# A change to a kernel

A Trainium2 kernel in raw Bass. Each change is traced through the code before it is run; then its result is given, and at the end why.

## The inputs

From the reference program:

~~~python
kernel_name = 'mk_macaron_d1_jaxref_r8_90f061'
~~~

The reference program's inputs, by name, type and shape:

~~~text
L0_attn_x: float32 [8, 1024, 128]
L0_attn_W_in: float32 [128, 772]
L0_attn_conv_w: float32 [512, 4]
L0_attn_conv_b: float32 [512]
L0_attn_dt_bias: float32 [4]
L0_attn_A_log: float32 [4]
L0_attn_D: float32 [4]
L0_attn_norm_w: float32 [256]
L0_attn_W_out: float32 [256, 128]
L0_ffn_router_w: float32 [8, 128]
L0_ffn_w_gate: float32 [8, 128, 256]
L0_ffn_w_up: float32 [8, 128, 256]
L0_ffn_w_down: float32 [8, 256, 128]
~~~

## The kernel

This version passes the check below. Parts that the changes do not touch are left out, as marked.

~~~python
import concourse.bass as bass
from concourse import mybir
from contextlib import ExitStack
P = 128
D = 128
BATCH, SEQ = 8, 1024
N = BATCH * SEQ
# ... lines 8 to 14 stand in the diff
HEADS, HD = 4, 64
STATE = 128
CONV = INNER + 2 * STATE
CH = CONV // P
CONV_K = 4
ZW = INNER + HEADS
CT = SEQ // P
# ... lines 22 to 27 stand in the diff
i32 = mybir.dt.int32
ALU = mybir.AluOpType
# ... lines 30 to 32 left out
class Group:
    def __init__(self, index, first, tiles, pair, x_home, y_home):
        self.index, self.first, self.tiles, self.pair = index, first, tiles, pair
        self.x_home, self.y_home = x_home, y_home
        self.end = first + tiles
        self.pairs = tiles + SPARE
        self.pair_end = pair + self.pairs
def groups_of(sizes, x_homes, y_homes):
    out, first, pair = [], 0, 0
    for i, (n, x_home, y_home) in enumerate(zip(sizes, x_homes, y_homes)):
# ... lines 43 to 52 stand in the diff
class Chain:
    def __init__(self, eng, sem, base=0):
        self.eng, self.sem, self.base, self.n = eng, sem, base, 0
    def __call__(self, ins):
        ins.then_inc(self.sem, 1)
        self.n += 1
        self.eng.wait_ge(self.sem, self.base + self.n)
def bc(ap, shape):
    return ap.broadcast_to(shape)
def need(eng, sem, count):
    if count > 0:
        eng.wait_ge(sem, count)
def build(nc, io, out):
    ctx = ExitStack()
    with ctx:
        def sb(name, shape, dt=fp32):
            return ctx.enter_context(nc.sbuf_tensor(name, shape, dt))
        def sem(name):
            return ctx.enter_context(nc.semaphore(name))
        b_x = ctx.enter_context(nc.psum_tensor("bank0", [P, 512], fp32))
        b_r = ctx.enter_context(nc.psum_tensor("bank1", [P, 512], fp32))
        b_gu = [ctx.enter_context(nc.psum_tensor(f"banks{2 + 2 * i}", [P, 1024], fp32)) for i in range(2)]
        b_h = ctx.enter_context(nc.psum_tensor("bank6", [P, 512], fp32))
        b_dn = ctx.enter_context(nc.psum_tensor("bank7", [P, 512], fp32))
# ... lines 77 to 83 left out
        after = sb("after", [P, P])
        ones = sb("ones", [P, P])
        rank8 = sb("rank8", [P, E])
        earlier8 = sb("earlier8", [P, E, E])
# ... lines 88 to 94 stand in the diff
        conv_b = sb("conv_b", [P, CH])
        w_out = sb("w_out", [P, 2, D])
        dt_bias = sb("dt_bias", [P, HEADS])
        neg_a = sb("neg_a", [P, HEADS])
# ... lines 99 to 103 left out
        xd_dram = [nc.dram_tensor(f"x_dispatched{h}", ((2 * (n + SPARE) - 1) * P, D), fp32, kind="Internal").ap()
                   for h, n in enumerate(X_HOMES)]
        yd_dram = [nc.dram_tensor(f"y_dispatched{h}", ((2 * (n + SPARE) - 1) * P, D), fp32, kind="Internal").ap()
# ... lines 107 to 117 left out
        class Norms:
# ... lines 119 to 123 left out
            def __init__(self):
                self.st = sb("ln_stats", [P, CT, 6])
                self.mv = sb("ln_moments", [P, CT, 2])
                self.var = sb("ln_var", [P, CT])
                self.tmp = sb("ln_newton", [P, CT])
                self.rstd = sb("ln_rstd", [P, CT])
                self.shift = sb("ln_shift", [P, CT])
                self.more = sb("ln_rstd_and_one", [P, CT])
            def stats(self, chain, t):
                chain(nc.vector.bn_stats(self.st[:, t % CT, :], x_sb[:, t, :]))
# ... lines 134 to 137 left out
            def aggregate(self, chain):
                for c in range(CT):
                    last = nc.vector.bn_aggr(self.mv[:, c, :], self.st[:, c, :])
                chain(last)
            def first_guess(self, dve, chain, b):
                chain(nc.vector.tensor_scalar(self.var[:], self.mv[:, :, 1], LN_EPS, None, ALU.add))
                if b:
                    dve.wait_ge(self.s_plus, 2 * b)
                guess(chain, self.rstd[:], self.var[:])
                refine(chain, self.rstd[:], self.var[:], self.tmp[:], 1)
            def refined(self, chain):
                refine(chain, self.rstd[:], self.var[:], self.tmp[:], 2)
                chain(nc.vector.tensor_scalar(self.more[:], self.rstd[:], 1.0, None, ALU.add))
                nc.vector.scalar_tensor_tensor(out=self.shift[:], in0=self.mv[:, :, 0], scalar=-1.0, in1=self.rstd[:],
                                               op0=ALU.mult, op1=ALU.mult).then_inc(self.s_factors, 1)
# ... lines 153 to 169 left out
            def __init__(self):
                self.xT = [sb("xT_high", [D, 4 + SEQ], f32r), sb("xT_low", [D, 4 + SEQ], f32r)]
                self.s_tr = sem("m_turned")
                self.s_xh = sem("m_xT_high")
                self.s_xl = sem("m_xT_low")
                self.s_pad = sem("m_pad")
# ... lines 176 to 192 left out
        class MixerWeights:
            STEPS = CONV_K + 2
            def __init__(self, tb):
                self.w_in = tb("w_in", [D, ZW + CONV])
                self.cw = tb("conv_w_rows", [D, CONV_K, CONV])
                self.scaled = tb("w_scaled", [D, CONV])
                self.norm_w = tb("norm_w", [P, 2])
                self.s_in = sem("mixer_weights_in")
                self.s_a_in = sem("mixer_a_in")
                self.s_a = sem("mixer_a_exp")
                self.s_al = sem("mixer_a_clamped")
                self.s_chain = sem("mixer_weights_chain")
            def load(self, act, n):
                to, of = ((self.w_in[:], io["W_in"]), (self.cw[:], io["conv_wT"].partition_broadcast(P)),
# ... lines 207 to 209 left out
                act.dma_start(to, of).then_inc(self.s_in, 16)
# ... lines 211 to 234 left out
                nc.scalar.activation(neg_a[:], neg_a[:], ACT.Exp).then_inc(self.s_a, 1)
            def negate_a(self, dve, c):
# ... lines 237 to 243 stand in the diff
                self.s_const = sem("constants_made")
                self.s_zero = sem("zeros_made")
                self.s_raw = [sem(f"raw_loaded{e}") for e in range(E)]
                self.s_high = sem("weights_high")
                self.s_split = sem("weights_split")
                self.s_wst = sem("weights_stored")
                self.s_fill = [sem(f"filled{n}") for n in range(len(self.FILLS))]
            def load_x(self, sp, b):
                sp.dma_start(x_sb[:, CT * b:CT * b + CT, :],
                             io["x"][b * SEQ:(b + 1) * SEQ, :].rearrange("(t p) d -> p t d", p=P)).then_inc(self.s_x[b], 16)
            def load_raw(self, sp, e):
# ... lines 255 to 261 stand in the diff
                eng.wait_ge(self.s_zero, 1)
                at = first * P
                for n, r in (((end - first) // 4 * 4, 4), ((end - first) % 4, (end - first) % 4)):
                    if n:
                        to = xd_dram[home][at:at + n * P, :].rearrange("(j p r) d -> p j (r d)", p=P, r=r)
                        eng.dma_start(to, bc(zeros[:, 0:r * D].unsqueeze(1), list(to.shape))).then_inc(self.s_fill[part], 16)
                        at += n * P
            def wait_filled(self, eng, part):
                _, first, end = self.FILLS[part]
                eng.wait_ge(self.s_fill[part], 16 * (((end - first) // 4 > 0) + ((end - first) % 4 > 0)))
# ... lines 272 to 287 stand in the diff
                sp.dma_start(w_dram[e * P:(e + 1) * P, :], w_res[:, e, :].bitcast(fp32)).then_inc(self.s_wst, 16)
            def pool(self, pool):
# ... lines 290 to 296 left out
                down = dict(pattern=[[-1, P]], base=0, channel_multiplier=1)
# ... lines 298 to 308 left out
                pool.sem_inc(self.s_const, 1)
        gate = sb("gate", [P, 2, TILES])
# ... lines 311 to 325 stand in the diff
            s_both = sem("both_added")
            def __init__(self, tb, layer, groups):
                self.shift = TILES * layer
                self.rows = [yd_dram[g.y_home][0:(2 * g.pairs - 1) * P, :] for g in groups for _ in range(g.tiles)]
# ... lines 330 to 336 stand in the diff
                if t >= 2:
                    pool.wait_ge(self.s_back[(n - 2) % 4], 32 * ((n - 2) // 4 + 1))
                for k in range(2):
# ... lines 340 to 347 stand in the diff
                y = self.y_in[n % 4]
                nc.vector.scalar_tensor_tensor(out=x_sb[:, t, :], in0=y[0][:], scalar=gate[:, 0, t:t + 1],
                                               in1=x_sb[:, t, :], op0=ALU.mult, op1=ALU.add).then_inc(self.s_one, 1)
                dve.wait_ge(self.s_one, n + 1)
                nc.vector.scalar_tensor_tensor(out=x_sb[:, t, :], in0=y[1][:], scalar=gate[:, 1, t:t + 1],
                                               in1=x_sb[:, t, :], op0=ALU.mult, op1=ALU.add).then_inc(self.s_both, 1)
        class Router:
            def __init__(self, tag, tb, groups, best=None):
# ... lines 356 to 396 left out
            def stats(self, dve, c, tiles, first):
                for t in tiles:
                    last = nc.vector.bn_stats(self.st[:, t - first, :], x_sb[:, t, :])
                c(last)
# ... lines 401 to 405 left out
            def aggregate(self, c, s):
                for j in range(s.start, s.stop):
                    last = nc.vector.bn_aggr(self.mv[:, j, :], self.st[:, j, :])
                c(last)
            def first_guess(self, dve, c, first, s):
                c(nc.vector.tensor_scalar(self.var[:, s], self.mv[:, s, 1], LN_EPS, None, ALU.add))
                need(dve, self.s_xn, first // 2)
                guess(c, self.rstd[:, s], self.var[:, s])
                refine(c, self.rstd[:, s], self.var[:, s], self.newton[:, s], 1)
            def refined(self, dve, c, s):
                refine(c, self.rstd[:, s], self.var[:, s], self.newton[:, s], 2)
                self.shifts(dve, s)
# ... lines 418 to 502 left out
            def bases(self, dve, c, g, ps):
                n = g.tiles
                full = [P, n, E]
                at = self.at[:, 0:n, :]
                c(nc.vector.tensor_reduce(self.first[:], self.cmp8[:], AX.X, ALU.add))
                c(nc.vector.tensor_scalar(self.base[:], self.first[:], float(P), None, ALU.mult))
                nc.vector.tensor_tensor(at, ps.rearrange("p (j e) -> p j e", e=E), bc(self.base[:].unsqueeze(1), full), ALU.add
                                        ).then_inc(self.s_cread, 1)
                dve.wait_ge(self.s_cread, g.index + 1)
            def rows(self, dve, c, g, k):
                n = g.tiles
                tiles = slice(g.first, g.end)
                work, work2, at = self.work[:, 0:n, :], self.work2[:, 0:n], self.at[:, 0:n, :]
# ... lines 516 to 530 left out
            def sigmoid(self, act, groups):
                tiles = slice(groups[0].first, groups[-1].end)
                act.wait_ge(self.s_selb, groups[-1].index + 1)
                nc.scalar.activation(gate[:, :, tiles], self.best[:, :, tiles], ACT.Sigmoid).then_inc(self.s_gt, 1)
            def gates(self, dve, c, groups, made):
                tiles = slice(groups[0].first, groups[-1].end)
                total = self.gsum[:, tiles]
                dve.wait_ge(self.s_gt, made)
                c(nc.vector.tensor_tensor(total, gate[:, 0, tiles], gate[:, 1, tiles], ALU.add))
                c(nc.vector.tensor_scalar(total, total, 1e-10, None, ALU.add))
                c(nc.vector.reciprocal(total, total))
# ... lines 542 to 548 stand in the diff
                    sent = self.s_sent[2 * (t % 2) + k]
                    need(pool, sent, 16 * (t // 2))
# ... lines 551 to 568 stand in the diff
                self.xr = first_rows.xr if first_rows else [tb(f"xr{i}", [P, 2, D]) for i in range(XB)]
                self.xh = [tb(f"xh{i}", [D, 2 * P], f32r) for i in range(3)]
# ... lines 571 to 580 stand in the diff
                self.s_xh = sem(f"{tag}_x_high")
                self.s_xl = sem(f"{tag}_x_low")
                self.s_gu = sem(f"{tag}_gate_up")
# ... lines 584 to 595 stand in the diff
            def rows(self, home, i):
                at = 2 * (i - self.group[i].pair) * P
                return home[at:at + self.live(i) * P, :].rearrange("(j p) d -> p j d", p=P)
            def load(self, sp, i):
                if i < self.loaded:
                    return
                need(sp, self.s_tr, i - XB + 1)
                if i == self.group[i].pair:
                    self.router.wait_sent(sp, self.group[i].end)
# ... lines 605 to 615 stand in the diff
                    pe.wait_ge(self.router.s_tab, g.index + 1)
                    last = min(i + 4, g.pair_end)
                    values = nc.values_load_multi_w_load_instructions(
                        expert_of[0:1, 2 * i:2 * last], engines=[mybir.EngineType.PE], min_val=0, max_val=E - 1,
                        skip_runtime_bounds_check_because="a count of eight comparisons, the first of them true, less one")[1]
                    for n, v in enumerate(values):
                        self.offsets[2 * i + n] = v
# ... lines 623 to 633 stand in the diff
                for u in range(self.live(i)):
                    last = pe.transpose(b_x[:, u * P:(u + 1) * P], self.xr[i % XB][:, u, :], ident[:])
                last.then_inc(self.s_tr, 1)
            def gate_up(self, pe, i):
# ... lines 638 to 640 left out
                for u in range(self.live(i)):
                    w = self.weights(i, u)
                    to = b_gu[i % 2][:, u * 512:(u + 1) * 512]
                    high, low = self.xh[i % 3][:, u * P:(u + 1) * P], self.xl[i % 3][:, u * P:(u + 1) * P]
                    pe.matmul(to, high, w[:, 0:2 * H], start=True, stop=False)
                    pe.matmul(to, low, w[:, 0:2 * H], start=False, stop=False)
                    last = pe.matmul(to, high, w[:, 2 * H:4 * H], start=False, stop=True)
# ... lines 648 to 669 stand in the diff
                need(act, self.s_hf, i - 1)
# ... lines 671 to 692 stand in the diff
                n = self.live(i)
# ... lines 694 to 705 stand in the diff
                n = self.live(i) * P
# ... lines 707 to 718 stand in the diff
                if 0 <= i < self.pairs:
                    self.gate_up(pe, i)
                if 0 <= i - 1 < self.pairs:
# ... lines 722 to 726 left out
            def act_step(self, act, i):
                if i < -2:
                    return
# ... lines 730 to 747 stand in the diff
                    self.out_rows(dve, i - 2)
        class FirstRows:
            def __init__(self, tb, g):
                self.g = g
                self.xr = [tb(f"xr{i}", [P, 2, D]) for i in range(XB)]
                self.s_xr = [sem(f"e2_rows_in{i}") for i in range(XB)]
            def load(self, sp, router):
                router.wait_sent(sp, self.g.end)
                for i in range(XB):
                    rows = xd_dram[self.g.x_home][2 * i * P:2 * (i + 1) * P, :].rearrange("(j p) d -> p j d", p=P)
                    sp.dma_start(self.xr[i][:], rows).then_inc(self.s_xr[i], 16)
        class LastRows:
            def __init__(self, tb):
                self.ob = tb("out_rows1", [P, CT, D])
                self.ssq = tb("ssq1", [P, CT])
                self.ssq2 = tb("ssq21", [P, CT])
                self.s_q2 = sem("m_ssq2")
                self.s_x2 = sem("m_new_x")
            def factors(self, dve, ch, r):
                rows, route = slice(CT, 2 * CT), slice(0, CT)
# ... lines 768 to 777 left out
            def finish(self, dve, r):
                dve.wait_ge(norms.s_plus, 2 * BATCH)
                for c in range(CT):
                    t = TILES - CT + c
                    last = nc.vector.scalar_tensor_tensor(out=x_sb[:, t, :], in0=self.ob[:, c, :], scalar=r.rstd[:, CT + c:CT + c + 1],
# ... lines 783 to 785 left out
        def mixer(tmp, r, s_w2, setup, first_rows, kept, stored, gates1):
            def tb(name, shape, dt=fp32):
                return tmp.enter_context(nc.sbuf_tensor(name, shape, dt))
# ... lines 789 to 856 left out
            groups = [(k, h) for h in range(2) for k in range(CH)]
# ... lines 858 to 861 left out
            STATS, NORM, TURN, LOGITS, CHOOSE, COUNTS, ROWS, TABLE = (6, 7), 10, 11, 13, 14, 15, 16, 20
# ... lines 863 to 865 left out
            SEND = [CT * g.end // CT + COUNTS + 1 for g in LAYER2[0:2]]
# ... lines 867 to 871 left out
            def sends(t):
                for g in LAYER2[0:2]:
                    at = g.first + 2 * (t - SEND[g.index])
# ... lines 875 to 878 left out
            with nc.Block(no_gpsimd_drain=True) as block:
                @block.gpsimd
                def _(pool):
                    def skip(t):
                        pool.wait_ge(s_tc, t + 1)
                        if t >= 2:
                            pool.wait_ge(s_y, t - 1)
# ... lines 886 to 892 left out
                    for t in range(TILES):
                        if t + 1 < TILES:
                            skip(t + 1)
# ... lines 896 to 908 stand in the diff
                    sp.wait_ge(s_y, TILES - CT)
# ... lines 910 to 919 stand in the diff
                    def turn(b):
# ... lines 921 to 923 left out
                    def conv(b, g, first_tap=0, last_tap=CONV_K - 1):
# ... lines 925 to 931 left out
                        for tap in range(first_tap, last_tap + 1):
                            at = 1 + tap + 512 * h
# ... lines 934 to 938 left out
                    def zdt(b, c):
# ... lines 940 to 942 left out
                        at = 4 + P * c
# ... lines 944 to 1210 left out
                def _(dve):
# ... lines 1212 to 1320 left out
                    def finish_rows(b):
                        dve.wait_ge(norms.s_plus, 2 * b + 2)
                        for c in range(CT):
                            last = nc.vector.scalar_tensor_tensor(out=x_sb[:, CT * b + c, :], in0=ob[b % 2][:, c, :],
# ... lines 1325 to 1384 left out
        R_LG, R_TOT = 2 * P, 2 * P + MOST * E
# ... lines 1386 to 1393 left out
        EVEN = (0, 0, 1, 1, 2, 3, 3, 3, 4, 5, 5)
        WIDE = (0, 1, 2, 2, 3, 4, 4, 5, 6, 7, 8)
        AHEAD_OF_PAIRS = (0, 0, 1, 1, 2, 3, 3, 3, 4, 4, 5)
        class Placing:
            def __init__(self, r, g, part_first, taken, chosen, stages):
                self.r, self.g, self.part_first, self.taken, self.chosen = r, g, part_first, taken, chosen
                self.stages = stages
                self.bases_read = chosen + stages[BASES]
                self.rows_known = chosen + stages[ROWS2]
                self.known = chosen + stages[TABLE]
# ... lines 1404 to 1435 left out
        class Beside(Placing):
            def __init__(self, r, g, part, part_first, taken, start, stages, norm_first=None):
                self.part, self.start = part, start
                self.norm_first = part_first if norm_first is None else norm_first
                self.k0 = part_first // 2
                self.nk = g.end // 2 - self.k0
                super().__init__(r, g, part_first, taken, start + self.nk, stages)
# ... lines 1443 to 1458 left out
        def first_stage(tmp, mixer_weights, setup):
            def tb(name, shape, dt=fp32):
                return tmp.enter_context(nc.sbuf_tensor(f"f1_{name}", shape, dt))
            r = Router("r1", tb, LAYER1, gate)
            combine = Combine(tb, 0, LAYER1)
            early = LAYER1[2]
# ... lines 1465 to 1480 stand in the diff
            def group_with(t):
                return [g for g in LAYER1 if g.first <= t < g.end][0]
# ... lines 1483 to 1489 left out
            with nc.Block(no_gpsimd_drain=True) as block:
                @block.sync
                def _(sp):
                    setup.load_x(sp, 0)
                    sp.dma_start(rw_sb[:], io["router_wT"]).then_inc(setup.s_rw, 16)
# ... lines 1495 to 1502 left out
                    setup.load_x(sp, 5)
                    sp.wait_ge(setup.s_split, 3)
                    setup.fill(sp, 2)
# ... lines 1506 to 1513 stand in the diff
                @block.gpsimd
                def _(pool):
                    setup.pool(pool)
                    for g in LAYER1:
                        setup.wait_filled(pool, g.index)
                        for t in range(g.first, g.end):
                            r.scatter_paced(pool, ex, g, t, released(g))
                    for t in range(SOON):
# ... lines 1522 to 1528 stand in the diff
                    pe.wait_ge(setup.s_const, 1)
                    pe.wait_ge(setup.s_rw, 16)
                    for g in LAYER1[0:2]:
# ... lines 1532 to 1542 left out
                    for i in range(-3, PAIRS1 + 2):
                        if i == 0:
                            pe.wait_ge(setup.s_split, E)
# ... lines 1546 to 1548 left out
                        if i == PAIRS1 - 1:
                            pe.wait_ge(ex.s_xl, PAIRS1)
                            turned.turn(pe, 0, 0, first_bank[0])
                            pe.wait_ge(ex.s_hf, PAIRS1 - 1)
                            turned.turn(pe, 0, 1, first_bank[1])
                @block.scalar
                def _(act):
# ... lines 1556 to 1569 left out
                    nc.scalar.activation(warm[:], upto[:, 0:1], ACT.Silu)
                    for i in range(-3, PAIRS1 + 2):
# ... lines 1572 to 1579 stand in the diff
                            turned.high(act, 0, 0, first_bank[0])
# ... lines 1581 to 1588 left out
                def _(dve):
                    c = Chain(dve, r.s_ch)
                    ln_chain = Chain(dve, norms.s_chain)
                    def loaded(g):
                        for b in range(g.first // CT, (g.end + CT - 1) // CT):
                            dve.wait_ge(setup.s_x[b], 16)
# ... lines 1595 to 1610 left out
                    dve.wait_ge(setup.s_const, 1)
# ... lines 1612 to 1619 left out
                    for e in range(E):
                        setup.low(dve, e)
                    for i in range(-3, PAIRS1 + 2):
# ... lines 1623 to 1646 stand in the diff
                            r.gates(dve, c, fetched_here, 1)
                        if i == WEIGHTS:
# ... lines 1649 to 1656 left out
                        if 1 <= t <= CT:
                            combine.wait_done(dve, t)
# ... lines 1659 to 1667 left out
        def last_stage(tmp, r, s_w2, setup, first_rows, last_rows):
            combine = Combine(lambda name, shape, dt=fp32: tmp.enter_context(nc.sbuf_tensor(f"f2_{name}", shape, dt)), 1, LAYER2)
            s_out = sem("out_stored")
            last = LAYER2[3]
# ... lines 1672 to 1678 stand in the diff
            LAG = 8
            SETTLED = 3
# ... lines 1681 to 1683 left out
            FETCH = []
# ... lines 1685 to 1687 left out
            with nc.Block(no_gpsimd_drain=True) as block:
                @block.sync
                def _(sp):
                    def store_out(t):
                        combine.wait_done(sp, t + 2)
# ... lines 1693 to 1703 left out
                    for t in range(stored, TILES, 2):
                        store_out(t)
# ... lines 1706 to 1712 stand in the diff
                    for g in LAYER2:
                        ex.wait_stored(pool, g.pair_end)
# ... lines 1715 to 1721 stand in the diff
                        if i == 0:
                            pe.wait_ge(ex.s_w, 16 * E)
                        ex.pe_step(pe, i)
# ... lines 1725 to 1735 left out
                def _(dve):
                    c = Chain(dve, r.s_ch, r.chained)
                    for i in range(-2, PAIRS2 + 2):
# ... lines 1739 to 1745 left out
                        if i in (0, 1):
                            at = last.first + 4 * i
# ... lines 1748 to 1757 left out
        setup = Setup()
# ... lines 1759 to 1761 left out
        with ExitStack() as tmp:
            r2 = Router("r2", lambda name, shape, dt=fp32: tmp.enter_context(nc.sbuf_tensor(f"r2_{name}", shape, dt)), LAYER2)
            s_w2 = sem("e2_weights_loaded")
            def kept(name, shape, dt=fp32):
                return tmp.enter_context(nc.sbuf_tensor(f"kept_{name}", shape, dt))
# ... lines 1767 to 1772 left out
def kernel(**inputs):
# ... lines 1774 to 1784 left out
    for name in _INS:
        a = np.ascontiguousarray(given[name])
        arrays[f"in_{name}_dram"] = a
        io[name] = nc.dram_tensor(f"in_{name}_dram", a.shape, mybir.dt.from_np(a.dtype), kind="ExternalInput").ap()
# ... lines 1789 to 1792 left out
~~~

## The check

Each version is built for the chip and then run in the instruction-level simulator with its race detector on. The run must end, and the outputs must be finite and agree with the reference within bounds. A version can fail by a data race, a semaphore race, a deadlock, NaN or inf, wrong values, a read of memory that it has not written, or a refusal by the build. The simulator fills memory that was never written with NaN and refuses most reads of bytes that still belong to an earlier tile.

## Change 1, to the kernel above

~~~diff
--- before.py
+++ after.py
@@ -8,7 +8,7 @@
 TILES = N // P
 E = 8
 H = 256
-WROW = 4 * H + 4 * D
+WROW = 4 * H + 2 * D
 DOWN = 4 * H
 LN_EPS = 1e-5
 INNER = 2 * D
@@ -22,6 +22,7 @@
 FLOOR = -110.0
 SPARE = E // 2
 XB = 4
+YB = 4
 fp32 = mybir.dt.float32
 f32r = mybir.dt.float32r
 bf16 = mybir.dt.bfloat16
@@ -43,10 +44,10 @@
         out.append(Group(i, first, n, pair, x_home, y_home))
         first, pair = out[-1].end, out[-1].pair_end
     return out
-X_HOMES = (16, 20, 16, 24)
-Y_HOMES = (8, 16, 16, 16, 24)
-LAYER1 = groups_of((8, 8, 12, 16, 20), (0, 1, 2, 0, 1), (0, 1, 2, 3, 4))
-LAYER2 = groups_of((24, 16, 16, 8), (3, 1, 2, 0), (4, 1, 2, 0))
+X_HOMES = (24, 16, 20, 8)
+Y_HOMES = (8, 16, 20, 24)
+LAYER1 = groups_of((8, 12, 20, 24), (0, 1, 2, 0), (0, 1, 2, 3))
+LAYER2 = groups_of((24, 16, 16, 8), (0, 2, 1, 3), (3, 2, 1, 0))
 PAIRS1, PAIRS2 = LAYER1[-1].pair_end, LAYER2[-1].pair_end
 MOST = max(Y_HOMES)
 SOON = 2 * SEQ // P
@@ -88,7 +89,6 @@
         thresh = sb("thresh", [P, MOST])
         tile_no = sb("tile_no", [P, 2 * (MOST + SPARE)])
         zeros = sb("zeros", [P, 4 * D])
-        cleared = sb("cleared", [P, 192])
         rw_sb = sb("rw_sb", [D, E])
         wc = [sb("wc_high", [D, CONV_K, CONV], f32r), sb("wc_low", [D, CONV_K, CONV], f32r)]
         wz = [sb("wz_high", [D, ZW], f32r), sb("wz_low", [D, ZW], f32r)]
@@ -237,7 +237,7 @@
                 dve.wait_ge(self.s_a, 1)
                 c(nc.vector.tensor_scalar(neg_a[:], neg_a[:], -1.0, None, ALU.mult))
         class Setup:
-            FILLS = [(0, 0, 23), (1, 0, 23), (2, 0, 31), (0, 23, 39), (1, 23, 47), (3, 0, 55), (2, 31, 39)]
+            FILLS = [(0, 0, 23), (1, 0, 31), (2, 0, 47), (0, 23, 55), (1, 31, 39), (3, 0, 23)]
             def __init__(self):
                 self.s_x = [sem(f"x_loaded{b}") for b in range(BATCH)]
                 self.s_rw = sem("router_loaded")
@@ -255,7 +255,7 @@
                 raw = w_res[:, e, :].bitcast(fp32)
                 sp.dma_start(raw[:, 2 * H:3 * H], io["w_gate"][e]).then_inc(self.s_raw[e], 16)
                 sp.dma_start(raw[:, 3 * H:4 * H], io["w_up"][e]).then_inc(self.s_raw[e], 16)
-                sp.dma_start(raw[:, DOWN:].rearrange("p (c k d) -> p c k d", c=2, k=2)[:, :, 1, :],
+                sp.dma_start(raw[:, DOWN:].rearrange("p (c d) -> p c d", c=2),
                              io["w_down"][e].rearrange("(c p) d -> p c d", p=P)).then_inc(self.s_raw[e], 16)
             def fill(self, eng, part):
                 home, first, end = self.FILLS[part]
@@ -272,16 +272,11 @@
             def high(self, act, e):
                 act.wait_ge(self.s_raw[e], 48)
                 w = w_res[:, e, :]
-                nc.scalar.activation(w[:, 0:2 * H], w[:, 2 * H:4 * H].bitcast(fp32), ACT.Copy)
-                down = w[:, DOWN:].rearrange("p (c k d) -> p c k d", c=2, k=2)
-                nc.scalar.activation(down[:, :, 0, :], down[:, :, 1, :].bitcast(fp32), ACT.Copy).then_inc(self.s_high, 1)
+                nc.scalar.activation(w[:, 0:2 * H], w[:, 2 * H:4 * H].bitcast(fp32), ACT.Copy).then_inc(self.s_high, 1)
             def low(self, dve, e):
                 dve.wait_ge(self.s_high, e + 1)
                 w = w_res[:, e, :]
-                down = w[:, DOWN:].rearrange("p (c k d) -> p c k d", c=2, k=2)
                 nc.vector.tensor_tensor(w[:, 2 * H:4 * H], w[:, 2 * H:4 * H].bitcast(fp32), w[:, 0:2 * H].bitcast(fp32),
-                                        ALU.subtract)
-                nc.vector.tensor_tensor(down[:, :, 1, :], down[:, :, 1, :].bitcast(fp32), down[:, :, 0, :].bitcast(fp32),
                                         ALU.subtract).then_inc(self.s_split, 1)
             def store(self, sp, e):
                 sp.wait_ge(self.s_split, e + 1)
@@ -311,15 +306,6 @@
         gsum = sb("gate_sum", [P, TILES])
         row = [sb("row1", [P, TILES], i32), sb("row2", [P, TILES], i32)]
         expert_of = sb("expert_of", [P, 2 * max(PAIRS1, PAIRS2)], i32)
-        class Apart:
-            def __init__(self):
-                self.s_cleared = sem("cleared")
-                self.n = 0
-            def __call__(self, pool):
-                nc.gpsimd.memset(cleared[:], 0.0).then_inc(self.s_cleared, 1)
-                self.n += 1
-                pool.wait_ge(self.s_cleared, self.n)
-        keep_apart = Apart()
         class Combine:
             s_back = [sem(f"rows_back{i}") for i in range(4)]
             s_one = sem("first_added")
@@ -330,7 +316,7 @@
                 self.y_in = [[tb(f"y_in{i}{k}", [P, D]) for k in range(2)] for i in range(4)]
             def wait_done(self, eng, tiles):
                 eng.wait_ge(self.s_both, tiles + self.shift)
-            def pool(self, pool, t, apart=False):
+            def pool(self, pool, t):
                 n = t + self.shift
                 if n >= 4:
                     pool.wait_ge(self.s_both, n - 3)
@@ -340,8 +326,6 @@
                     nc.gpsimd.indirect_dma_start(out=self.y_in[n % 4][k][:], out_offset=None, in_=self.rows[t],
                                                  in_offset=bass.IndirectOffsetOnAxis(ap=row[k][:, t:t + 1], axis=0)
                                                  ).then_inc(self.s_back[n % 4], 16)
-                    if apart:
-                        keep_apart(pool)
             def dve(self, dve, t):
                 n = t + self.shift
                 dve.wait_ge(self.s_back[n % 4], 32 * (n // 4 + 1))
@@ -542,7 +526,7 @@
                 for k in range(2):
                     c(nc.vector.scalar_tensor_tensor(out=gate[:, k, tiles], in0=gate[:, k, tiles], scalar=0.5, in1=total,
                                                      op0=ALU.mult, op1=ALU.mult))
-            def scatter(self, pool, g, t, apart=False):
+            def scatter(self, pool, g, t):
                 if t == g.first:
                     pool.wait_ge(self.s_row, g.index + 1)
                 for k in range(2):
@@ -551,18 +535,16 @@
                     nc.gpsimd.indirect_dma_start(out=xd_dram[g.x_home], in_=xn_sb[:, t, :], in_offset=None,
                                                  out_offset=bass.IndirectOffsetOnAxis(ap=row[k][:, t:t + 1], axis=0)
                                                  ).then_inc(sent, 16)
-                    if apart:
-                        keep_apart(pool)
             def scatter_paced(self, pool, ex, g, t, pair):
                 if pair >= 0:
                     pool.wait_ge(ex.s_gu, pair + 1)
-                self.scatter(pool, g, t, g.first > 0)
+                self.scatter(pool, g, t)
             def wait_sent(self, eng, tiles):
                 for s in self.s_sent:
                     eng.wait_ge(s, 16 * (tiles // 2))
         class Experts:
-            def __init__(self, tag, tb, groups, router, two_banks, first_rows=None):
-                self.groups, self.router, self.two_banks = groups, router, two_banks
+            def __init__(self, tag, tb, groups, router, first_rows=None):
+                self.groups, self.router = groups, router
                 self.group = [g for g in groups for _ in range(g.pairs)]
                 self.pairs = len(self.group)
                 self.loaded = XB if first_rows else 0
@@ -571,10 +553,8 @@
                 self.xl = [tb(f"xl{i}", [D, 2 * P], f32r) for i in range(3)]
                 self.sg = [tb(f"sg{i}", [P, 2, H]) for i in range(2)]
                 self.hf = [tb(f"hf{i}", [P, 2, H]) for i in range(2)]
-                self.hh = [tb(f"hh{i}", [P, 4, P], f32r) for i in range(2)]
-                self.hl = [tb(f"hl{i}", [P, 4, P], f32r) for i in range(2)]
-                self.yl = [tb(f"yl{i}", [P, 2, D]) for i in range(2)]
-                self.yr = [tb(f"yr{i}", [P, 2, D]) for i in range(2)]
+                self.hT = [tb(f"hT{i}", [P, 4, P]) for i in range(2)]
+                self.yr = [tb(f"yr{i}", [P, 2, D]) for i in range(YB)]
                 self.s_w = None
                 self.s_xr = first_rows.s_xr if first_rows else [sem(f"{tag}_rows_in{i}") for i in range(XB)]
                 self.s_tr = sem(f"{tag}_x_turned")
@@ -584,12 +564,10 @@
                 self.s_sg = sem(f"{tag}_silu")
                 self.s_hf = sem(f"{tag}_hidden")
                 self.s_ht = sem(f"{tag}_hidden_turned")
-                self.s_hh = sem(f"{tag}_hidden_high")
-                self.s_hl = sem(f"{tag}_hidden_low")
+                self.s_hT = sem(f"{tag}_hidden_in_sbuf")
                 self.s_dn = sem(f"{tag}_down")
-                self.s_ylow = sem(f"{tag}_out_low")
                 self.s_y = sem(f"{tag}_out_rows")
-                self.s_yo = [sem(f"{tag}_out_stored{i}") for i in range(2)]
+                self.s_yo = [sem(f"{tag}_out_stored{i}") for i in range(YB)]
                 self.offsets = {}
             def live(self, i):
                 return 1 if i == self.group[i].pair_end - 1 else 2
@@ -605,11 +583,11 @@
                 sp.dma_start(self.xr[i % XB][:, 0:self.live(i), :], self.rows(xd_dram[self.group[i].x_home], i)).then_inc(self.s_xr[i % XB], 16)
             def store(self, sp, i):
                 sp.wait_ge(self.s_y, i + 1)
-                need(sp, self.s_yo[i % 2], 16 * (i // 2))
-                sp.dma_start(self.rows(yd_dram[self.group[i].y_home], i), self.yr[i % 2][:, 0:self.live(i), :]).then_inc(self.s_yo[i % 2], 16)
+                need(sp, self.s_yo[i % YB], 16 * (i // YB))
+                sp.dma_start(self.rows(yd_dram[self.group[i].y_home], i), self.yr[i % YB][:, 0:self.live(i), :]).then_inc(self.s_yo[i % YB], 16)
             def wait_stored(self, eng, pairs):
-                for i in range(2):
-                    eng.wait_ge(self.s_yo[i], 16 * ((pairs + 1 - i) // 2))
+                for i in range(YB):
+                    eng.wait_ge(self.s_yo[i], 16 * ((pairs + YB - 1 - i) // YB))
             def registers(self, pe, i):
                 g = self.group[i]
                 if (i - g.pair) % 4 == 0:
@@ -623,11 +601,7 @@
             def weights(self, i, u):
                 return w_res[:, ds(self.offsets[2 * i + u], 1), :].rearrange("p e f -> p (e f)")
             def out_bank(self, i):
-                return b_r if i >= self.two_banks and (i - self.two_banks) % 2 == 0 else b_dn
-            def out_bank_free(self, pe, i):
-                if i == self.two_banks:
-                    pe.wait_ge(self.router.s_cread, len(self.groups))
-                need(pe, self.s_y, i - 1 if i >= self.two_banks else i)
+                return b_dn[:, 2 * D * (i % 2):2 * D * (i % 2) + 2 * D]
             def turn(self, pe, i):
                 pe.wait_ge(self.s_xr[i % XB], 16 * (i // XB + 1))
                 need(pe, self.s_xl, i)
@@ -648,22 +622,22 @@
                 last.then_inc(self.s_gu, 1)
             def turn_h(self, pe, i):
                 pe.wait_ge(self.s_hf, i + 1)
-                need(pe, self.s_hl, i)
+                need(pe, self.s_hT, i)
                 for u in range(self.live(i)):
                     for c in range(2):
                         last = pe.transpose(b_h[:, (2 * u + c) * P:(2 * u + c + 1) * P],
                                             self.hf[i % 2][:, u, c * P:(c + 1) * P], ident[:])
                 last.then_inc(self.s_ht, 1)
             def down(self, pe, i):
-                pe.wait_ge(self.s_hl, i + 1)
-                self.out_bank_free(pe, i)
+                pe.wait_ge(self.s_hT, i + 1)
+                need(pe, self.s_y, i - 1)
                 for u in range(self.live(i)):
                     w = self.weights(i, u)
-                    to = self.out_bank(i)[:, u * 2 * D:(u + 1) * 2 * D]
+                    to = self.out_bank(i)[:, u * D:(u + 1) * D]
                     for c in range(2):
-                        at = DOWN + c * 2 * D
-                        pe.matmul(to, self.hh[i % 2][:, 2 * u + c, :], w[:, at:at + 2 * D], start=(c == 0), stop=False)
-                        last = pe.matmul(to[:, 0:D], self.hl[i % 2][:, 2 * u + c, :], w[:, at:at + D], start=False, stop=(c == 1))
+                        at = DOWN + c * D
+                        last = pe.matmul(to, self.hT[i % 2][:, 2 * u + c, :], w[:, at:at + D].bitcast(fp32),
+                                         start=(c == 0), stop=(c == 1))
                 last.then_inc(self.s_dn, 1)
             def silu(self, act, i):
                 act.wait_ge(self.s_gu, i + 1)
@@ -671,22 +645,17 @@
                 n = self.live(i)
                 nc.scalar.activation(self.sg[i % 2][:, 0:n, :], b_gu[i % 2][:].rearrange("p (u f) -> p u f", u=2)[:, 0:n, 0:H],
                                      ACT.Silu).then_inc(self.s_sg, 1)
-            def hidden_high(self, act, i):
+            def hidden_copy(self, act, i):
                 act.wait_ge(self.s_ht, i + 1)
                 need(act, self.s_dn, i - 1)
                 n = 2 * self.live(i)
-                nc.scalar.activation(self.hh[i % 2][:, 0:n, :], b_h[:, 0:n * P].rearrange("p (u f) -> p u f", f=P), ACT.Copy
-                                     ).then_inc(self.s_hh, 1)
+                nc.scalar.activation(self.hT[i % 2][:, 0:n, :], b_h[:, 0:n * P].rearrange("p (u f) -> p u f", f=P), ACT.Copy
+                                     ).then_inc(self.s_hT, 1)
             def x_high(self, act, i):
                 act.wait_ge(self.s_tr, i + 1)
                 need(act, self.s_gu, i - 2)
                 n = self.live(i) * P
                 nc.scalar.activation(self.xh[i % 3][:, 0:n], b_x[:, 0:n], ACT.Copy).then_inc(self.s_xh, 1)
-            def out_low(self, act, i):
-                act.wait_ge(self.s_dn, i + 1)
-                n = self.live(i)
-                both = self.out_bank(i)[:].rearrange("p (u k d) -> p u k d", u=2, k=2)
-                nc.scalar.activation(self.yl[i % 2][:, 0:n, :], both[:, 0:n, 1, :], ACT.Copy).then_inc(self.s_ylow, 1)
             def hidden(self, dve, i):
                 dve.wait_ge(self.s_sg, i + 1)
                 need(dve, self.s_ht, i - 1)
@@ -694,12 +663,6 @@
                 nc.vector.tensor_tensor(self.hf[i % 2][:, 0:n, :], self.sg[i % 2][:, 0:n, :],
                                         b_gu[i % 2][:].rearrange("p (u f) -> p u f", u=2)[:, 0:n, H:], ALU.mult
                                         ).then_inc(self.s_hf, 1)
-            def hidden_low(self, dve, i):
-                dve.wait_ge(self.s_hh, i + 1)
-                need(dve, self.s_dn, i - 1)
-                n = 2 * self.live(i)
-                nc.vector.tensor_tensor(self.hl[i % 2][:, 0:n, :], b_h[:, 0:n * P].rearrange("p (u f) -> p u f", f=P),
-                                        self.hh[i % 2][:, 0:n, :].bitcast(fp32), ALU.subtract).then_inc(self.s_hl, 1)
             def x_low(self, dve, i):
                 dve.wait_ge(self.s_xh, i + 1)
                 need(dve, self.s_gu, i - 2)
@@ -707,12 +670,11 @@
                 nc.vector.tensor_tensor(self.xl[i % 3][:, 0:n], b_x[:, 0:n], self.xh[i % 3][:, 0:n].bitcast(fp32), ALU.subtract
                                         ).then_inc(self.s_xl, 1)
             def out_rows(self, dve, i):
-                dve.wait_ge(self.s_ylow, i + 1)
-                need(dve, self.s_yo[i % 2], 16 * (i // 2))
+                dve.wait_ge(self.s_dn, i + 1)
+                need(dve, self.s_yo[i % YB], 16 * (i // YB))
                 n = self.live(i)
-                both = self.out_bank(i)[:].rearrange("p (u k d) -> p u k d", u=2, k=2)
-                nc.vector.tensor_tensor(self.yr[i % 2][:, 0:n, :], both[:, 0:n, 0, :], self.yl[i % 2][:, 0:n, :], ALU.add
-                                        ).then_inc(self.s_y, 1)
+                nc.vector.tensor_copy(self.yr[i % YB][:, 0:n, :], self.out_bank(i)[:, 0:n * D].rearrange("p (u d) -> p u d", d=D)
+                                      ).then_inc(self.s_y, 1)
             def pe_step(self, pe, i):
                 if i < -2:
                     return
@@ -730,18 +692,14 @@
                 if 0 <= i < self.pairs:
                     self.silu(act, i)
                 if 0 <= i - 1 < self.pairs:
-                    self.hidden_high(act, i - 1)
+                    self.hidden_copy(act, i - 1)
                 if i + 2 < self.pairs:
                     self.x_high(act, i + 2)
-                if i >= 2:
-                    self.out_low(act, i - 2)
             def dve_step(self, dve, i):
                 if i < -2:
                     return
                 if 0 <= i < self.pairs:
                     self.hidden(dve, i)
-                if 0 <= i - 1 < self.pairs:
-                    self.hidden_low(dve, i - 1)
                 if i + 2 < self.pairs:
                     self.x_low(dve, i + 2)
                 if i >= 2:
@@ -896,13 +854,13 @@
                         if t + AHEAD + 2 < TILES:
                             combine.pool(pool, t + AHEAD + 2)
                         if t == SEND[0]:
-                            setup.wait_filled(pool, 5)
+                            setup.wait_filled(pool, 3)
                         for n in sends(t):
                             r.scatter(pool, GROUP_OF[n // CT], n)
                 @block.sync
                 def _(sp):
+                    setup.fill(sp, 4)
                     setup.fill(sp, 5)
-                    setup.fill(sp, 6)
                     def weights(e):
                         sp.dma_start(w_res[:, e, :].bitcast(fp32), w_dram[e * P:(e + 1) * P, :]).then_inc(s_w2, 16)
                     sp.wait_ge(s_mid, TILES - CT)
@@ -910,10 +868,8 @@
                     for e in range(E // 2):
                         weights(e)
                     first_rows.load(sp, r)
-                    for e, read, count in ((4, s_tk, TILES), (5, s_g, TILES), (6, s_mid, TILES), (7, s_y, TILES)):
-                        sp.wait_ge(read, count)
-                        if e == 6:
-                            sp.wait_ge(s_y, TILES - CT + 2)
+                    for e, read in ((4, s_tk), (5, s_tk), (6, s_g), (7, s_mid)):
+                        sp.wait_ge(read, TILES)
                         weights(e)
                 @block.tensor
                 def _(pe):
@@ -1465,16 +1421,16 @@
             warm = tb("warm", [P, 1])
             fetched_here = [g for g in LAYER1 if g.first < SOON]
             beside = [Placing(r, early, early.first, early.index, -3, AHEAD_OF_PAIRS)]
-            for g, start, stages in zip(LAYER1[3:], (4, 17), (EVEN, WIDE)):
-                beside.append(Beside(r, g, g.index, g.first, g.index, start, stages))
-            ex = Experts("e1", tb, LAYER1, r, beside[-1].bases_read + 1)
+            late = LAYER1[3]
+            beside.append(Beside(r, late, late.index, late.first, late.index, 11, EVEN))
+            ex = Experts("e1", tb, LAYER1, r)
             WEIGHTS = 38
             BACK = PAIRS1 - SOON - 12
             def released(g):
                 return LAYER1[g.index - 3].pair_end if g.index >= 3 else -1
             LOADS = 26
-            STATS = range(3, 3 + 7)
-            MOMENTS = {1: (0, 1, 2), 2: (10, 11, 14)}
+            STATS = range(2, 2 + 6)
+            MOMENTS = (8, 9, 10)
             LAG = 8
             first_banks = (b_h, b_dn)
             first_bank = (b_x[:], b_gu[PAIRS1 % 2][:, 0:512])
@@ -1506,8 +1462,8 @@
                     for i in range(PAIRS1 + LAG):
                         if i < PAIRS1:
                             ex.load(sp, i)
-                        if i in (8, 10):
-                            setup.load_x(sp, 6 if i == 8 else 7)
+                        if i in (4, 5):
+                            setup.load_x(sp, 6 if i == 4 else 7)
                         if i >= LAG:
                             ex.store(sp, i - LAG)
                     sp.wait_ge(setup.s_wst, 16 * E)
@@ -1522,7 +1478,7 @@
                         if t in (g.first for g in LAYER1):
                             ex.wait_stored(pool, group_with(t).pair_end)
                         pool.wait_ge(ex.s_gu, BACK + t + 1)
-                        combine.pool(pool, t, True)
+                        combine.pool(pool, t)
                     turned.pad(pool)
                 @block.tensor
                 def _(pe):
@@ -1572,8 +1528,8 @@
                         ex.act_step(act, i)
                         for s in beside:
                             s.act(act, i)
-                        if i in (6, 10):
-                            setup.fill(act, 3 if i == 6 else 4)
+                        if i == 6:
+                            setup.fill(act, 3)
                         if i >= 6 and i % 8 == 6 and i // 8 < E:
                             setup.store(act, i // 8)
                         if i == PAIRS1 - 1:
@@ -1623,24 +1579,17 @@
                         ex.dve_step(dve, i)
                         for s in beside:
                             s.dve(dve, c, i)
-                        if i == -3:
-                            loaded(LAYER1[3])
-                            r.stats(dve, c, range(LAYER1[3].first, LAYER1[3].end), LAYER1[3].first)
                         if i in STATS:
-                            g = LAYER1[4]
-                            if i == STATS[0]:
-                                loaded(g)
-                            at = g.first + 3 * (i - STATS[0])
-                            r.stats(dve, c, range(at, min(at + 3, g.end)), g.first)
-                        for n in (1, 2):
-                            g = LAYER1[2 + n]
-                            s = slice(0, g.tiles)
-                            if i == MOMENTS[n][0]:
-                                r.aggregate(c, s)
-                            if i == MOMENTS[n][1]:
-                                r.first_guess(dve, c, g.first, s)
-                            if i == MOMENTS[n][2]:
-                                r.refined(dve, c, s)
+                            at = late.first + 4 * (i - STATS[0])
+                            dve.wait_ge(setup.s_x[at // CT], 16)
+                            r.stats(dve, c, range(at, at + 4), late.first)
+                        s = slice(0, late.tiles)
+                        if i == MOMENTS[0]:
+                            r.aggregate(c, s)
+                        if i == MOMENTS[1]:
+                            r.first_guess(dve, c, late.first, s)
+                        if i == MOMENTS[2]:
+                            r.refined(dve, c, s)
                         if i == -3:
                             mixer_weights.negate_a(dve, c)
                         if i == 51:
@@ -1672,7 +1621,7 @@
             beside = [Beside(r, LAYER2[2], 0, CT * (BATCH - 2), BATCH - 2, -1, CLOSE),
                       Beside(r, last, 1, last.first, BATCH - 1, 7, WIDE, CT * (BATCH - 2))]
             ex = Experts("e2", lambda name, shape, dt=fp32: tmp.enter_context(nc.sbuf_tensor(f"e2_{name}", shape, dt)),
-                         LAYER2, r, beside[1].bases_read + 1, first_rows)
+                         LAYER2, r, first_rows)
             ex.s_w = s_w2
             SIGMOID = beside[1].known
             GATES = SIGMOID + 1
@@ -1706,7 +1655,8 @@
                     sp.wait_ge(s_out, 16 * TILES // 2)
                 @block.gpsimd
                 def _(pool):
-                    setup.wait_filled(pool, 6)
+                    for part in (4, 5):
+                        setup.wait_filled(pool, part)
                     for g in LAYER2[2:]:
                         for t in range(g.first, g.end):
                             r.scatter_paced(pool, ex, g, t, FIRST_SENT + t - LAYER2[2].first)
@@ -1715,7 +1665,7 @@
                         for t in range(g.first, g.end):
                             if FETCH[t] < PAIRS2:
                                 pool.wait_ge(ex.s_gu, FETCH[t] + 1)
-                            combine.pool(pool, t, FETCH[t] < PAIRS2)
+                            combine.pool(pool, t)
                 @block.tensor
                 def _(pe):
                     for i in range(-2, PAIRS2 + 2):
~~~

### Trace

1. The hunks in order:
- `WROW` goes from 1536 to 1280 columns, and `YB = 4` is new.
- Homes and groups change: layer 1 is (8, 12, 20, 24), layer 2 keeps its sizes with other homes.
- `cleared` and `Apart` go, with the `apart` arguments.
- `FILLS` has six parts.
- The down weights become one plain fp32 copy, so `high` and `low` lose their down halves.
- `Experts`: `hh`, `hl`, `yl` go; `hT` and four `yr` come; `s_yo` has four entries; `out_bank` becomes halves of `b_dn`.
- `down`, `hidden_copy` and `out_rows` are rewritten.
- Mixer: fill numbers and the waits before the weight reload change.
- First stage: `late`, `STATS`, `MOMENTS`, x loads and fills. Last stage: it waits for parts 4 and 5.

2. Do the homes hold their groups? A home of n tiles has 2(n+4)-1 blocks: x gives 55, 39, 47, 23. Layer 1 needs 23 (x0), 31 (x1), 47 (x2), 55 (x0). Layer 2 needs 55 (x0), 39 (x2, has 47), 39 (x1), 23 (x3). The y homes give 23, 39, 47, 55; layer 1 needs 23, 31, 47, 55 and layer 2 uses y3, y2, y1, y0 for 55, 39, 39, 23. All fit, and no y home repeats within a layer.

3. Is every block zeroed before it can be read? x0 has parts 0 and 3 (0..23, 23..55), x1 has parts 1 and 4 (0..31, 31..39), x2 has part 2, x3 has part 5. Layer 1 group g waits part g, and group 3 also inherits part 0 of x0. Mixer group 0 waits part 3; group 1 uses x2, complete since part 2. The last stage waits parts 4 and 5. Part 3 has 32 blocks, one DMA, and `wait_filled` gives 16*(1+0); part 5 has 20+3, two DMAs, 32. The counts agree.

4. Can group 3 overwrite x0 while group 0 is still read? `released` gives `LAYER1[0].pair_end` = 12, so the scatter waits `s_gu` >= 13. Gate/up 12 follows the turns of pairs 0..11, which waited for those row loads. Closed.

5. Down weights. `raw[:, DOWN:]` is 256 columns, c=2 by 128. The third DMA still brings `s_raw[e]` to 48; `high` waits 48, `low` waits `s_high`, PE waits `s_split` E. The plain down bytes therefore precede the matmul. In `down`, `w[:, at:at + D].bitcast(fp32)` and `self.hT` are both fp32, K=128, with 128 output columns. The first c starts and the second stops. No f32r operand reads unrounded bytes, because f32r matmuls use only columns 0:4H. The layer 2 reload covers all 1280 columns.

6. `hT` reuse: pair i writes slot i%2 after `s_dn` >= i-1, when down i-2 has finished. PE `turn_h` i waits `s_hT` >= i, so `b_h` has been read by ACT. No second reader remains, since `hidden_low` is gone with `s_hl`. Closed.

7. `yr` with four slots: pair 5 uses slot 1, DVE waits `s_yo[1]` >= 16, the store of pair 1. Store 5 repeats that wait, so one DMA per semaphore is in flight. `wait_stored(80)`: (80+3-i)//4 = 20 for each i. For 12: 3 each. For 28: 7 each. Correct, and the full 16 per DMA is required as the Trainium skill's DMA page asks.

8. `out_bank`: pair i uses columns 256*(i%2) to +256 of bank 7. `down` i waits `s_y` >= i-1, so pair i-2's half has been copied out. Bytes are safe. Is the bank? Pair 5 writes columns 256..511 once `s_y` is 4; `out_rows(4)` reads columns 0..255 and signals only 5. DVE step 5 is `hidden(5)`, `x_low(7)`, `out_rows(3)`, and `out_rows(4)` stands in step 6. Hidden 5 feeds hT 5, so PE may start down 5 before `out_rows(4)` ends. Nothing printed orders the two.

9. The Trainium skill's PSUM page says a TensorE write beside a VectorE read in one bank and quadrant collides on silicon even at disjoint columns. This is a real hardware exposure. Whether the simulator's detector judges by bank or by byte is not shown. `start=True` clears written bits of the whole bank, but pair 4's groups are already stopped and MATMULs run in program order, so no accumulation is lost.

10. Stage timing. `late` is tiles 40..63, x blocks 5, 6, 7. `STATS` 2..7 gives at = 40, 44, 48, 52, 56, 60, waiting on `s_x[5]`, `[5]`, `[6]`, `[6]`, `[7]`, `[7]`. Sync issues blocks 6 and 7 at i = 4 and 5, after waits for turns 0 and 1, which come at PE steps -2 and -1. No cycle.

11. `MOMENTS` are 8, 9, 10 and the beside work starts at 11. `first_guess` waits `s_xn` 40//2 = 20, the count of pairs of tiles before `late`. `nk` = 32-20 = 12, so choosing starts at 23, and with `EVEN` (stages up to 5) the table is known by about 28. Its first pair is 52. The body of `Beside` is left out; the printed numbers leave room.

12. Combine: `fetched_here` is groups 0 and 1, tiles 0..19, covering `SOON` 16. `BACK` = 80-16-12 = 52, and tile 8 also waits for stores to pair 28. The removed memsets only delayed the Pool queue; slot reuse still waits `s_both` and `s_sent`, and the combine still waits for both DMAs through 32 on `s_back`.

13. The reload waits become `s_tk`, `s_tk`, `s_g`, `s_mid` for experts 4..7, and the `s_y` waits go. Which mixer buffers lie in `w_res` is in left-out lines, so this cannot be settled. The shift of each wait to a later expert fits rows 1 KiB shorter.

14. Space falls: the hidden buffers by 4 KiB, `cleared` by 768 bytes; `yl` and `yr` trade evenly.

15. The counts, homes, fills and semaphore values all close. The riskiest access is the half-bank output in `b_dn`; its bytes close by `need(pe, self.s_y, i - 1)`, while bank sharing with `out_rows(i - 1)` stays unordered. The second risk is the reload over unseen mixer buffers. The forecast is a pass, with a reported bank conflict as the main alternative.

Verdict before the run: it passes the check (chance of passing: 62 in 100).

### Result

The version failed with a data race.

~~~text
PsumBankConflict: PSUM bank conflict (core 0): PE WRITE(bank7) and the earlier DVE READ(bank7) both use PSUM bank 7, partitions 0-31, and nothing orders them: the earlier instruction is DVE instruction #225 and engine PE is only synchronized with DVE instructions through #224.
Prior Instruction I-8898 : DVE TensorCopy wait:S[e1_down]>=1 out=[dt.float32@f1_yr0_set:[[256, 128], [1, 256]]] in=[dt.float32@bank7_set:[[512, 128], [1, 256]]]  update:S[e1_out_rows]++1
Current Instruction I-1640 :  PE Matmult out=[dt.float32@bank7_set+256:[[512, 128], [1, 128]]] in=[dt.float32@shared_set:R[PE_tmp_1638][[12352, 128], [1, 128]], dt.float32@f1_hT1_set:[[512, 128], [1, 128]]] start_tensor_calc=True stop_tensor_calc=False tile_size=(128, 128) tile_position=(0, 0) 
~~~

## Trying a fix

Steps 8 and 9 found it: DVE #225 is `out_rows(0)` reading `f1_yr0`'s half of bank 7; PE, synchronized through #224, starts `down(1)` from `f1_hT1` at +256. The repair must supply `s_y >= i`, because halves share the bank; `b_r` may still serve the router.

~~~diff
--- before.py
+++ after.py
@@ -631,5 +631,5 @@
             def down(self, pe, i):
                 pe.wait_ge(self.s_hT, i + 1)
-                need(pe, self.s_y, i - 1)
+                need(pe, self.s_y, i)
                 for u in range(self.live(i)):
                     w = self.weights(i, u)
~~~

`down(i)` now follows `out_rows(i - 1)`, and `out_rows(i)` already waits for `s_dn`, so accesses to bank 7 alternate. The kernel before the change used the same count for its single-bank pairs, so a deadlock is unlikely. No space or increment changes. The main risk is a second fault: the weight reload over mixer buffers, whose waits rest partly on left-out lines, or the new stage timing. Chance of passing: 77 in 100.

The patched version passed the check.

The run bears out that `s_y >= i` orders `down` and `out_rows` on bank 7, and the check reports no second fault; the patched version was not run on a chip. It cures the fault and gives up the overlap of `down(i)` with `out_rows(i - 1)`. "The repair must supply `s_y >= i`" is too wide: `s_y >= i` serves one bank, and alternating `b_r` and `b_dn`, as before the change, also allows i - 1. That `b_r` "may still serve the router" rests partly on left-out lines, and "accesses to bank 7 alternate" is shown only for `down` and `out_rows`: `first_banks` names `b_dn` too, and its use is left out.

## Why change 1 failed

The message judges by bank and partitions, so disjoint columns need an order too. Before the change `out_bank_free` gave it: i on one bank, and i - 1 once pairs alternated between `b_r` and `b_dn`, with `s_cread` first freeing `b_r`. A chip is exposed too: the Trainium skill's PSUM page measures such a pair as `PSUM_COLLISION`, with mostly wrong reads, where the two overlap in time.

The trace in hindsight. Steps 8 and 9 hold on the pair of accesses and the missing wait, on pair 5 where the first case is pair 1. What went wrong is the weight given to a true sentence of step 9: "Whether the simulator's detector judges by bank or by byte is not shown." The printed check names data races as a failure, and the PSUM page says to guard by bank × quadrant, not by address, so the unordered pair should have weighed towards a failure. Step 15 repeated that the bank stays unordered and still forecast a pass.

Trying i = 1 would have shown the missing order at its plainest: `need` with count 0 waits for nothing. The removed `need(pe, self.s_y, i - 1 if i >= self.two_banks else i)` also showed that one bank needs i, and that i - 1 belongs to two banks.

Step 13's open question about the reload waits concerns lines that the patched version keeps unchanged, and it passed the check; that settles nothing for a chip.

To carry over. When a PSUM output moves from separate banks to halves of one bank, check that any two accesses to that bank by different engines, reads and writes alike, are ordered across the halves as well, because the ordering needed is per bank × quadrant and disjoint columns do not help. Try the pairs whose `need` count is zero or less, where it waits for nothing.
